# A change to a kernel

A Trainium2 kernel in raw Bass. Each change is traced through the code before it is run; then its result is given, and at the end why.

## The inputs

From the reference program:

~~~python
kernel_name = 'mk_seq_postln_d2_jaxref_r8_ebc5c9'
~~~

The reference program's inputs, by name, type and shape:

~~~text
L0_attn_x: float32 [16, 256, 128]
L0_attn_W_in: float32 [256, 128]
L0_attn_b_in: float32 [256]
L0_attn_conv_w: float32 [256, 1, 4]
L0_attn_conv_b: float32 [256]
L0_attn_W_x: float32 [64, 256]
L0_attn_b_x: float32 [64]
L0_attn_W_dt: float32 [64, 256]
L0_attn_b_dt: float32 [64]
L0_attn_A_log: float32 [64]
L0_attn_D_mat: float32 [64, 256]
L0_attn_W_out: float32 [128, 256]
L0_attn_b_out: float32 [128]
L0_ffn_router_gate: float32 [8, 128]
L0_ffn_w_gate: float32 [8, 512, 128]
L0_ffn_router_up: float32 [8, 128]
L0_ffn_w_up: float32 [8, 512, 128]
L0_ffn_router_down: float32 [8, 512]
L0_ffn_w_down: float32 [8, 128, 512]
L1_attn_ln_gamma: float32 [128]
L1_attn_ln_beta: float32 [128]
L1_attn_W_in: float32 [512, 128]
L1_attn_conv_w: float32 [256, 1, 4]
L1_attn_conv_b: float32 [256]
L1_attn_W_out: float32 [128, 256]
L1_attn_A: float32 [16, 16]
L1_attn_Bm: float32 [16, 256]
L1_attn_Cm: float32 [16, 256]
L1_ffn_Wqkv: float32 [6, 128, 3072]
L1_ffn_q_scale: float32 [6, 64]
L1_ffn_k_scale: float32 [6, 64]
L1_ffn_Wo: float32 [6, 1024, 128]
L1_ffn_ln_g: float32 [6, 128]
L1_ffn_ln_b: float32 [6, 128]
L1_ffn_W1: float32 [6, 128, 682]
L1_ffn_b1: float32 [6, 682]
L1_ffn_W2: float32 [6, 341, 128]
L1_ffn_b2: float32 [6, 128]
~~~

## The kernel

This version passes the check below. Parts that the changes do not touch are left out, as marked.

~~~python
from contextlib import ExitStack
import numpy as np
import concourse.bass as bass
from concourse import mybir
F32 = mybir.dt.float32
BF16 = mybir.dt.bfloat16
I32 = mybir.dt.int32
U32 = mybir.dt.uint32
ALU = mybir.AluOpType
ACT = mybir.ActivationFunctionType
AX = mybir.AxisListType
NSEQ, L, D, P = 16, 256, 128, 128
T = L // P
DI = 256
CI = DI // P
TAPS = 4
S0, S1 = 64, 16
NE, FI = 8, 512
CF = FI // P
DEPTH, HEADS, HD, WIN = 6, 16, 64, 32
NW = L // WIN
NG = 4
KEYS = 2 * WIN
HALF = D // 2
HC = 3
EPS = 1e-5
ROUNDS = 3
RS = 1 + 4 * ROUNDS
VRS = 3 + 3 * ROUNDS
MAGIC = float(0x5F3759DF)
class Steps:
    def __init__(self, ctx, nc, name, steps):
        self.sem = ctx.enter_context(nc.semaphore(name))
        self.index, k = {}, 0
        for s in steps.split():
            s, _, m = s.partition("*")
            k += int(m or 1)
            self.index[s] = k
        self.per = k
    def passed(self, n):
        return n * self.per
    def at(self, step, n, back=0):
        return n * self.per + (self.index[step] - back)
def later(n):
    return not isinstance(n, int) or n > 0
def each_sequence(eng, body):
    body(0)
    with eng.Fori(1, NSEQ) as s:
        body(s)
def at_rest(eng):
    eng.nop(nofuse=True)
def newton_rsqrt(eng, st, n, step, y, var, h, t):
    def own(k):
        count = st.at(step, n, RS - k)
        if not isinstance(count, int) or count > 0:
            eng.wait_ge(st.sem, count)
            at_rest(eng)
# ... lines 58 to 70 left out
    def own(k):
        v.wait_ge(st.sem, st.at(step, n, VRS - k))
# ... lines 73 to 84 left out
def layernorm_stats(v, st, n, src, stats, mv, step_in):
    for t in range(T):
        v.bn_stats(stats[:, t, :], src(t)).then_inc(st.sem, 1)
    v.wait_ge(st.sem, st.at(step_in + "bn", n))
    at_rest(v)
    for t in range(T):
        v.bn_aggr(mv[:, t, :], stats[:, t, :]).then_inc(st.sem, 1)
def rsqrt_seed(v, st, n, pre, var, bits):
    v.tensor_scalar(bits, var, 1, None, ALU.logical_shift_right).then_inc(st.sem, 1)
    v.wait_ge(st.sem, st.at(pre + "sh", n))
    v.tensor_scalar(bits, bits, -1.0, MAGIC, ALU.mult, ALU.add).then_inc(st.sem, 1)
def program(nc, I, out):
    top = ExitStack()
    with top:
        X = top.enter_context(nc.sbuf_tensor("X", [P, NSEQ, T, D], F32))
        ident = top.enter_context(nc.sbuf_tensor("ident", [P, P], F32))
# ... lines 101 to 104 left out
def tools(nc):
    ctx = ExitStack()
    def sb(name, shape, dt=F32):
        return ctx.enter_context(nc.sbuf_tensor(name, shape, dt))
    def ps(name, shape, dt=F32):
        return ctx.enter_context(nc.psum_tensor(name, shape, dt))
    return ctx, sb, ps
def ssm_phase(nc, I, X, ident):
    ctx, sb, ps = tools(nc)
    with ctx:
# ... lines 115 to 152 left out
        loaded = ctx.enter_context(nc.semaphore("a_loaded"))
        xl = ctx.enter_context(nc.semaphore("a_xl"))
        pset = ctx.enter_context(nc.semaphore("a_pset"))
        vset = ctx.enter_context(nc.semaphore("a_vset"))
        aset = ctx.enter_context(nc.semaphore("a_aset"))
        gset = ctx.enter_context(nc.semaphore("a_gset"))
        pe = Steps(ctx, nc, "a_pe", "xt u y")
        va = Steps(ctx, nc, "a_va", "pre rel wx om dbx scan res bn*2 ag*2 ve sh sd out*2")
        aa = Steps(ctx, nc, "a_aa", "xpad abs exp ln dA")
        ga = Steps(ctx, nc, "a_ga", f"stage rs*{RS}")
        LOADS = 11
        block = ctx.enter_context(nc.Block())
        @block.sync
        def _(e):
            for dst, src in [(ident[:, :], I["ident"]), (win[:, :, :], I["a_win"]), (wxd[:, :, :], I["a_wxd"]),
                             (cw[:, :, :], I["a_cw"]), (bias_in[:, :, :], I["a_bias_in"]), (svec[:, :], I["a_svec"]),
                             (dmt[:, :, :], I["a_dmt"]), (wot[:, :, :], I["a_wot"]), (bout[:, :], I["a_bout"]),
                             (ind[:, :], I["ind"]), (ones[:, :], I["ones"])]:
                e.dma_start(dst, src).then_inc(loaded, 16)
            e.dma_start(X[:, :, :, :], I["x"]).then_inc(xl, 16)
# ... lines 173 to 176 left out
            def sequence(s):
                if later(s):
                    e.wait_ge(pe.sem, pe.passed(s))
                at_rest(e)
                e.tensor_copy(xst[:, 0, :], X[:, s, :, :].rearrange("p t d -> p (t d)")).then_inc(ga.sem, 1)
                e.wait_ge(va.sem, va.at("sd", s))
                at_rest(e)
                newton_rsqrt(e, ga, s, "rs", y[:, :], ve[:, :], h[:, :], tt[:, :])
# ... lines 185 to 285 left out
def moe_phase(nc, I, X, ident):
    ctx, sb, ps = tools(nc)
    with ctx:
# ... lines 289 to 323 left out
        loaded = ctx.enter_context(nc.semaphore("b_loaded"))
        route = "mx*{0} ix*{0} xf df sm p0 p1 oh*{0} o2*{0} cb"
        pr_ = Steps(ctx, nc, "b_pe_r", f"xt lg ct*{2 * NE}")
        vr = Steps(ctx, nc, "b_dve_r", "lc " + route.format(2 * T) + f" xc*{T * 2 * NE}")
        ar = Steps(ctx, nc, "b_act_r", f"xT ex ctc*{2 * NE}")
        gr = Steps(ctx, nc, "b_pool_r", "st")
        pm_ = Steps(ctx, nc, "b_pe_m", "g*2 u ld d0 d1")
        vm = Steps(ctx, nc, "b_dve_m", "gu lc " + route.format(T) + f" acc0*{NE} acc1*{NE} bn*2 ag*2 ve nw*{VRS} out*2")
        am_ = Steps(ctx, nc, "b_act_m", "sig*2 ex")
        LOADS = 6
        block = ctx.enter_context(nc.Block())
        def passes(run, eng):
            run((0, 0), None)
            run((1, 1), (0, 0))
            with eng.Fori(0, (NSEQ - 2) // 2) as i:
                for p in range(2):
                    n = 2 * i + (2 + p)
                    run((n, p), (n - 1, 1 - p))
            run(None, (NSEQ - 1, 1))
        @block.sync
        def _(e):
            for dst, src in [(rgu[:, :], I["b_rgu"]), (iota[:, :], I["iota"]), (rd[:, :, :], I["b_rd"]),
                             (wg[:, :, :], I["b_wg"]), (wu[:, :, :], I["b_wu"]), (wd[:, :, :], I["b_wd"])]:
                e.dma_start(dst, src).then_inc(loaded, 16)
        @block.gpsimd
        def _(e):
            def run(R, M):
                if R:
                    n, p = R
                    if not isinstance(n, int) or n >= 2:
                        e.wait_ge(vm.sem, vm.at("acc1", n - 2))
                        at_rest(e)
                    e.tensor_copy(xst[p][:, :], X[:, n, :, :].rearrange("p t d -> p (t d)")).then_inc(gr.sem, 1)
            passes(run, e)
# ... lines 358 to 388 left out
            def run(R, M):
                if R:
                    n, p = R
                    e.wait_ge(pr_.sem, pr_.at("lg", n))
                    e.tensor_copy(lg[:, 0:2 * T, :], pm[1][:, 0:2 * T * NE].rearrange("p (j n) -> p j n", n=NE))\
                        .then_inc(vr.sem, 1)
                    top2(vr, ar, n, 0, 2 * T)
                    for x in range(2 * NE):
                        for t in range(T):
                            j = 2 * t + x // NE
                            e.tensor_scalar(xc[:, t, x, :], xst[p][:, t * D:(t + 1) * D], cb[:, j, x % NE:x % NE + 1],
                                            None, ALU.mult).then_inc(vr.sem, 1)
                if M:
                    m, p = M
                    e.wait_ge(am_.sem, am_.at("sig", m))
                    e.wait_ge(pm_.sem, pm_.at("u", m))
                    e.tensor_tensor(it[:, :, :].rearrange("p c l -> p (c l)"), pu[:, :], sig[:, :], ALU.mult).then_inc(vm.sem, 1)
                    e.wait_ge(pm_.sem, pm_.at("ld", m))
                    e.tensor_copy(lg[:, 2 * T:3 * T, :], pm[1][:, 0:T * NE].rearrange("p (j n) -> p j n", n=NE))\
                        .then_inc(vm.sem, 1)
                    top2(vm, am_, m, 2 * T, 3 * T)
                    for t in range(T):
                        e.wait_ge(pm_.sem, pm_.at(f"d{t}", m))
                        for x in range(NE):
                            if x:
                                e.wait_ge(vm.sem, vm.at(f"acc{t}", m, NE - x))
                            e.scalar_tensor_tensor(acc[:, t, :], pdown[t][:, x * D:(x + 1) * D], cb[:, 2 * T + t, x:x + 1],
                                                   acc[:, t, :] if x else xst[p][:, t * D:(t + 1) * D],
                                                   ALU.mult, ALU.add).then_inc(vm.sem, 1)
                    e.wait_ge(vm.sem, vm.at("acc1", m))
                    layernorm_stats(e, vm, m, lambda t: acc[:, t, :], stats, mv, "")
                    e.wait_ge(vm.sem, vm.at("ag", m))
                    e.tensor_scalar(ve[:, :], mv[:, :, 1], EPS, None, ALU.add).then_inc(vm.sem, 1)
                    vector_rsqrt(e, vm, m, "nw", y[:, :], ve[:, :], h[:, :], tt[:, :])
                    e.wait_ge(vm.sem, vm.at("nw", m))
                    for t in range(T):
                        e.tensor_scalar(X[:, m, t, :], acc[:, t, :], mv[:, t, 0:1], y[:, t:t + 1], ALU.subtract, ALU.mult)\
                            .then_inc(vm.sem, 1)
# ... lines 427 to 429 left out
            def run(R, M):
                if R:
                    n, p = R
                    e.wait_ge(pr_.sem, pr_.at("xt", n))
                    e.activation(xT[:, :], pm[0][:, 0:L], ACT.Copy).then_inc(ar.sem, 1)
                    e.wait_ge(vr.sem, vr.at("df", n))
                    e.activation(ex[:, 0:2 * T], df[:, 0:2 * T], ACT.Exp).then_inc(ar.sem, 1)
                if M:
                    m, q = M
                    for j in range(2):
                        e.wait_ge(pm_.sem, pm_.at("g", m, 1 - j))
                        if j == 0 and later(m):
                            e.wait_ge(vm.sem, vm.at("gu", m - 1))
                        e.activation(sig[:, j * 512:(j + 1) * 512], pg[:, j * 512:(j + 1) * 512], ACT.Silu).then_inc(am_.sem, 1)
                if R:
                    for x in range(2 * NE):
                        e.wait_ge(pr_.sem, pr_.at("ct", n, 2 * NE - 1 - x))
                        e.activation(xcT[p][:, x, :], pm[x % 2][:, 0:L], ACT.Copy).then_inc(ar.sem, 1)
                if M:
                    e.wait_ge(vm.sem, vm.at("df", m))
                    e.activation(ex[:, 2 * T:3 * T], df[:, 2 * T:3 * T], ACT.Exp).then_inc(am_.sem, 1)
            passes(run, e)
        @block.tensor
        def _(e):
            e.wait_ge(loaded, 16 * LOADS)
            def run(R, M):
# ... lines 456 to 464 left out
                def r_lg():
                    if R:
                        n, p = R
                        e.wait_ge(ar.sem, ar.at("xT", n))
                        if not isinstance(n, int) or n >= 2:
                            e.wait_ge(vm.sem, vm.at("lc", n - 2))
                        for t in range(T):
# ... lines 472 to 538 left out
def ssm2_phase(nc, I, X, ident):
    ctx, sb, ps = tools(nc)
    NK = 8
    with ctx:
# ... lines 543 to 563 left out
        y = sb("c_y", [P, 2, T])
        h = sb("c_h", [P, T])
        tt = sb("c_t", [P, T])
        px = ps("c_px", [P, 512])
# ... lines 568 to 572 left out
        loaded = ctx.enter_context(nc.semaphore("c_loaded"))
        vset = ctx.enter_context(nc.semaphore("c_vset"))
        pset = ctx.enter_context(nc.semaphore("c_pset"))
        gset = ctx.enter_context(nc.semaphore("c_gset"))
        pe = Steps(ctx, nc, "c_pe", f"xt v conv z dbl*{NK} k y")
        va = Steps(ctx, nc, "c_va", f"Ibn*2 Iag*2 Ive Ish Isd xh*2 v0 hd*{NK} ad*{NK} kc ky res bn*2 ag*2 ve sh sd out*2"
                   .replace(f"hd*{NK} ad*{NK}", " ".join(f"hd{k} ad{k}" for k in range(NK))))
        aa = Steps(ctx, nc, "c_aa", "xn sg*2 sz")
        ga = Steps(ctx, nc, "c_ga", f"Irs*{RS} rs*{RS}")
        LOADS = 9
        block = ctx.enter_context(nc.Block())
        @block.sync
        def _(e):
            for dst, src in [(winT[:, :], I["c_winT"]), (winu[:, :, :], I["c_winu"]),
                             (cwb[:, :, :], I["c_cw"].to_broadcast([P, TAPS, DI])),
                             (cvb[:, :], I["c_cvb"]), (gb[:, :], I["c_gb"]), (wot[:, :, :], I["c_wot"]),
                             (am[:, 0, :, :], I["c_am"]), (bmT[:, :, :], I["c_bmT"]), (cm[:, :], I["c_cm"])]:
                e.dma_start(dst, src).then_inc(loaded, 16)
# ... lines 591 to 705 left out
def transformer_phase(nc, I, X, ident, out):
    ctx, sb, ps = tools(nc)
    ORDER = [1, 3, 5, 7, 0, 2, 4, 6]
    N = HEADS * HD
    with ctx:
        X0 = sb("X0", [P, NSEQ, T, D])
        wqkv = sb("wqkv", [P, 3 * N])
        wo = sb("wo", [P, N // P, D])
# ... lines 714 to 726 left out
        sq = [sb(f"sq{i}", [P, N]) for i in range(2)]
        n2 = sb("n2", [P, 2, HEADS])
        nh = sb("nh", [P, 2, HEADS])
        nt = sb("nt", [P, 2, HEADS])
        rn = sb("rn", [P, 2, HEADS])
        qk = [sb(f"qk{i}", [P, HEADS, HD]) for i in range(4)]
        m2 = [sb(f"m2_{i}", [P, HEADS, HD]) for i in range(2)]
        rot = [sb(f"rot{i}", [P, N]) for i in range(2)]
        qT = [sb(f"qT{i}", [P, N // P, L]) for i in range(2)]
        kT = [sb(f"kT{i}", [P, N // P, WIN + L]) for i in range(2)]
        V = [sb(f"V{i}", [P, T, 2, N]) for i in range(2)]
        mx = sb("mx", [P, NG, NW])
        sm = sb("sm", [P, NG, NW])
        rc = sb("rc", [P, NG, NW])
        E = [sb(f"E{i}", [P, NW * KEYS]) for i in range(2)]
        PT = [sb(f"PT{i}", [P, NW * KEYS]) for i in range(2)]
        oT = sb("oT", [P, N // P, L])
        yin = sb("yin", [P, L])
        ys = sb("ys", [P, L + 1])
        stats = sb("stats", [P, T, 6])
        mv = sb("mv", [P, T, 2])
        ve = sb("ve", [P, T])
        yr = sb("yr", [P, T])
        yh = sb("yh", [P, T])
        yt = sb("yt", [P, T])
        xh = sb("xh", [P, T, D])
        xnT = sb("xnT", [P, L])
        gl = sb("gl", [P, HC, L])
        hh = sb("hh", [P, HC, L])
        fst = sb("fst", [P, NSEQ * T, 6])
        fmv = sb("fmv", [P, NSEQ * T, 2])
        fv = [sb(f"fv{i}", [P, NSEQ * T]) for i in range(4)]
        pQ = ps("pQ", [P, N])
        pM = [ps("pM0", [P, 512]), ps("pM1", [P, 512])]
        pC = ps("pC", [P, 512])
        pS = ps("pS", [P, NW * KEYS])
        pT = ps("pT", [P, 512])
        pO = ps("pO", [P, 512])
        pOV = [x[:, 0:L].rearrange("p (c t k) -> p c t k", c=2, t=T) for x in (pO, pT)]
        sem = {k: ctx.enter_context(nc.semaphore(k)) for k in
               ("const_loaded", "wqkv_loaded", "wo_loaded", "mlp_loaded", "rows_loaded", "v_setup", "g_setup",
                "tables", "v_shifted", "end_v", "stored")}
        root = Steps(ctx, nc, "end_g", f"rs*{RS}")
        PM = "v0a v0b tr0a tr0b tr1a tr1b v1a v1b tr2a tr2b tr3a tr3b"
        pa = Steps(ctx, nc, "pe_a", "xt qk0 v0a v0b qk1 qk2 qk3 tr0a tr0b tr1a tr1b v1a v1b tr2a tr2b tr3a tr3b")
        sa = Steps(ctx, nc, "act_a", "xs*2 sq0 cp0 v0a v0b sq1 cp1 sq2 cp2 sq3 cp3 tr0a tr0b tr1a tr1b v1a v1b "
                   "tr2a tr2b tr3a tr3b")
        va = Steps(ctx, nc, "dve_a", "rd0 rd1 mn0 r0sh r0sd qn0 qn1 cs0 sn0*2 cs1 sn1*2 rd2 rd3 mn1 r1sh r1sd "
                   "qn2 cs2 sn2*2 qn3 cs3 sn3*2")
        ga = Steps(ctx, nc, "pool_a", f"st rt0*{RS} ad0 ad1 rt1*{RS} ad2 ad3")
        pb = Steps(ctx, nc, "pe_b", "s0 pt0 s1 pv0 pt1 s2 pv1 pt2 s3 pv2 pt3 pv3 wo")
        sb_ = Steps(ctx, nc, "act_b", "ex0 pt0 ex1 ov0*2 pt1 ex2 ov1*2 pt2 ex3 ov2*2 pt3 ov3*2")
        vb = Steps(ctx, nc, "dve_b", " ".join(f"mx{g} su{g} sm{g} rc{g} no{g}" for g in range(4)) + " xa")
        pc = Steps(ctx, nc, "pe_c", "xt back xn h0 h1 h2 w2")
        sc = Steps(ctx, nc, "act_c", "sh*2 xn ge0 ge1 ge2")
        vc = Steps(ctx, nc, "dve_c", "bn*2 ag*2 ve sh sd xh*2 hid0 hid1 hid2 add")
        gc = Steps(ctx, nc, "pool_c", f"st rs*{RS}")
        block = ctx.enter_context(nc.Block())
        layer0 = {}
        def passes(run, eng):
            def one(n, s, l=None, lb=None, lc=None, ln=None):
                s, p = s if isinstance(s, tuple) else (s, s % 2)
                run((n, s, p, l), (n - 1, (s - 1) % NSEQ if isinstance(s, int) else s - 1, 1 - p, lb),
                    (n - 2, (s - 2) % NSEQ if isinstance(s, int) else s - 2, p, lc), (n + 1, None, 1 - p, ln))
            def middle(n0):
                with eng.Fori(0, (NSEQ - 6) // 2) as i:
                    for p in range(2):
                        s = 2 * i + (4 + p)
                        one(s if n0 is None else n0 + s, (s, p))
            layer0["now"] = True
            run(None, None, None, (0, 0, 0, 0))
            run((0, 0, 0, 0), None, None, (1, 1, 1, None))
            run((1, 1, 1, None), (0, 0, 0, 0), None, (2, 2, 0, None))
            one(2, 2, lc=0)
            one(3, 3)
            middle(None)
            one(NSEQ - 2, NSEQ - 2)
            layer0["now"] = False
            with eng.Fori(1, DEPTH) as l:
                n0 = l * NSEQ
                one(n0 - 1, NSEQ - 1, ln=l)
                one(n0, 0, l=l)
                one(n0 + 1, 1, lb=l)
                one(n0 + 2, 2, lc=l)
                one(n0 + 3, 3)
                middle(n0)
                one(n0 + (NSEQ - 2), NSEQ - 2)
            last = DEPTH * NSEQ
            run((last - 1, NSEQ - 1, 1, None), (last - 2, NSEQ - 2, 0, None), (last - 3, NSEQ - 3, 1, None), None)
            run(None, (last - 1, NSEQ - 1, 1, None), (last - 2, NSEQ - 2, 0, None), None)
            run(None, None, (last - 1, NSEQ - 1, 1, None), None)
        @block.sync
        def _(e):
            for dst, src in [(tab[:, :, :, :], I["tab"]), (mask[:, :], I["mask"]), (ones[:, :], I["ones"])]:
                e.dma_start(dst, src).then_inc(sem["const_loaded"], 16)
            def load(l, which):
                if which == "a":
                    e.dma_start(rows[:, :, :], I["rows"][l, :, :, :].to_broadcast([P, 4, HD])).then_inc(sem["rows_loaded"], 16)
                    e.dma_start(wqkv[:, :], I["wqkv"][l, :, :]).then_inc(sem["wqkv_loaded"], 16)
                elif which == "b":
                    e.dma_start(wo[:, :, :], I["wo"][l, :, :, :]).then_inc(sem["wo_loaded"], 16)
                else:
                    e.dma_start(w1[:, :, :], I["w1"][l, :, :, :]).then_inc(sem["mlp_loaded"], 16)
                    e.dma_start(w2[:, :, :], I["w2"][l, :, :, :]).then_inc(sem["mlp_loaded"], 16)
                    e.dma_start(vec[:, :], I["vec"][l, :, :]).then_inc(sem["mlp_loaded"], 16)
                    e.dma_start(b2[:, :], I["b2"][l, :, :]).then_inc(sem["mlp_loaded"], 16)
            def run(A, B, C, nxt):
                if A and A[3] is not None:
                    if later(A[0]):
                        e.wait_ge(sem["tables"], A[3] * 4 * T)
                        e.wait_ge(pa.sem, pa.at("v1b", A[0] - 1))
                    load(A[3], "a")
                if B and B[3] is not None:
                    if later(B[0]):
                        e.wait_ge(pb.sem, pb.at("wo", B[0] - 1))
                    load(B[3], "b")
                if C and C[3] is not None:
                    if later(C[0]):
                        e.wait_ge(pc.sem, pc.at("w2", C[0] - 1))
                    load(C[3], "c")
                if A:
                    n, s, par, l = A
                    if not layer0["now"] or not isinstance(n, int) or n >= 2:
                        e.wait_ge(pb.sem, pb.at("pv3", n - 2))
                    v, w = V[par][:, :, 0, :], V[par][:, :, 1, :]
                    e.wait_ge(sa.sem, sa.at("v0b", n))
                    e.dma_start(w[WIN:P, 0, :], v[0:P - WIN, 0, :]).then_inc(sem["v_shifted"], 16)
                    e.dma_start(w[0:WIN, 1, :], v[P - WIN:P, 0, :]).then_inc(sem["v_shifted"], 16)
                    e.wait_ge(sa.sem, sa.at("v1b", n))
                    e.dma_start(w[WIN:P, 1, :], v[0:P - WIN, 1, :]).then_inc(sem["v_shifted"], 16)
            passes(run, e)
            e.wait_ge(sem["end_v"], 4 + 3 * NSEQ * T)
            e.dma_start(out, X[:, :, :, :]).then_inc(sem["stored"], 16)
            e.wait_ge(sem["stored"], 16)
        @block.gpsimd
        def _(e):
            e.memset(xs[:, 0:WIN + 1], 0.0).then_inc(sem["g_setup"], 1)
            e.memset(ys[:, 0:1], 0.0).then_inc(sem["g_setup"], 1)
            for i in range(2):
                e.memset(kT[i][:, :, 0:WIN], 0.0).then_inc(sem["g_setup"], 1)
                e.memset(V[i][0:WIN, 0, 1, :], 0.0).then_inc(sem["g_setup"], 1)
            def run(A, B, C, nxt):
                if A:
                    n, s, par, l = A
                    if not layer0["now"]:
                        e.wait_ge(vc.sem, vc.at("add", n - NSEQ))
                    if later(n):
                        e.wait_ge(pa.sem, pa.at("xt", n - 1))
                    at_rest(e)
                    e.tensor_copy(xin[:, :], X[:, s, :, :].rearrange("p t d -> p (t d)")).then_inc(ga.sem, 1)
                if C:
                    n, s, par, l = C
                    e.wait_ge(vb.sem, vb.at("xa", n))
                    if later(n):
                        e.wait_ge(pc.sem, pc.at("xt", n - 1))
                    at_rest(e)
                    e.tensor_copy(yin[:, :], X[:, s, :, :].rearrange("p t d -> p (t d)")).then_inc(gc.sem, 1)
                def add(u):
                    if A:
                        n = A[0]
                        e.wait_ge(va.sem, va.at(f"sn{u}", n))
                        at_rest(e)
                        e.tensor_tensor(rot[u % 2][:, :], rot[u % 2][:, :], m2[u % 2][:, :, :].rearrange("p h d -> p (h d)"),
                                        ALU.add).then_inc(ga.sem, 1)
                def roots(t):
                    if A:
                        n = A[0]
                        e.wait_ge(va.sem, va.at(f"r{t}sd", n))
                        at_rest(e)
                        newton_rsqrt(e, ga, n, f"rt{t}", rn[:, :, :], n2[:, :, :], nh[:, :, :], nt[:, :, :])
                roots(0)
                if C:
                    e.wait_ge(vc.sem, vc.at("sd", C[0]))
                    at_rest(e)
                    newton_rsqrt(e, gc, C[0], "rs", yr[:, :], ve[:, :], yh[:, :], yt[:, :])
                add(0)
                add(1)
                roots(1)
                add(2)
                add(3)
            passes(run, e)
            e.wait_ge(sem["end_v"], 4 + 2 * NSEQ * T)
            at_rest(e)
            newton_rsqrt(e, root, 0, "rs", *(fv[i][:, :] for i in (2, 3, 0, 1)))
        @block.vector
        def _(e):
            e.wait_ge(sem["const_loaded"], 48)
            e.tensor_copy(maskb[:, :], mask[:, :]).then_inc(sem["v_setup"], 1)
            e.tensor_copy(identb[:, :], ident[:, :]).then_inc(sem["v_setup"], 1)
            e.tensor_copy(X0[:, :, :, :], X[:, :, :, :]).then_inc(sem["v_setup"], 1)
            e.wait_ge(sem["v_setup"], 3)
            def wide(a, shape):
                return a.to_broadcast(shape)
            def run(A, B, C, nxt):
                if A:
                    n, s, par, l = A
                    if l is not None:
                        e.wait_ge(sem["rows_loaded"], 16 * (l + 1))
                        if later(n):
# ... lines 926 to 931 left out
                def ev(g):
                    return E[g % 2][:, :].rearrange("p (w k) -> p w k", k=KEYS)
                def less_max(g):
                    if B:
                        b = B[0]
                        e.wait_ge(pb.sem, pb.at(f"s{g}", b))
                        e.tensor_reduce(mx[:, g, :], sv, AX.X, ALU.max).then_inc(vb.sem, 1)
                        e.wait_ge(vb.sem, vb.at(f"mx{g}", b))
                        e.tensor_tensor(ev(g), sv, wide(mx[:, g, :].unsqueeze(2), [P, NW, KEYS]), ALU.subtract).then_inc(vb.sem, 1)
                def by_sum(g):
                    if B:
                        b = B[0]
                        e.wait_ge(sb_.sem, sb_.at(f"ex{g}", b))
                        e.tensor_reduce(sm[:, g, :], ev(g), AX.X, ALU.add).then_inc(vb.sem, 1)
                        e.wait_ge(vb.sem, vb.at(f"sm{g}", b))
                        e.reciprocal(rc[:, g, :], sm[:, g, :]).then_inc(vb.sem, 1)
                        e.wait_ge(vb.sem, vb.at(f"rc{g}", b))
                        e.tensor_tensor(ev(g), ev(g), wide(rc[:, g, :].unsqueeze(2), [P, NW, KEYS]), ALU.mult).then_inc(vb.sem, 1)
                def norm2(u, A=A):
                    if A:
                        n = A[0]
                        e.wait_ge(sa.sem, sa.at(f"sq{u}", n))
                        e.tensor_reduce(n2[:, u % 2, :], sq[u % 2][:, :].rearrange("p (h d) -> p h d", d=HD), AX.X, ALU.add)\
                            .then_inc(va.sem, 1)
                def roots(t):
                    if A:
                        n = A[0]
                        e.wait_ge(va.sem, va.at(f"rd{2 * t + 1}", n))
                        e.tensor_scalar(n2[:, :, :], n2[:, :, :], 1e-24, None, ALU.max).then_inc(va.sem, 1)
                        e.wait_ge(va.sem, va.at(f"mn{t}", n))
                        rsqrt_seed(e, va, n, f"r{t}", n2[:, :, :].bitcast(I32), rn[:, :, :].bitcast(I32))
                def unit(u):
                    if A:
                        n = A[0]
                        e.wait_ge(sa.sem, sa.at(f"cp{u}", n))
                        e.wait_ge(ga.sem, ga.at(f"rt{u // 2}", n))
                        e.tensor_tensor(qk[u][:, :, :], qk[u][:, :, :],
                                        wide(rn[:, u % 2, :].unsqueeze(2), [P, HEADS, HD]), ALU.mult).then_inc(va.sem, 1)
                def rotate(u):
                    if A:
                        n = A[0]
                        t, w = u // 2, u % 2
                        e.wait_ge(va.sem, va.at(f"qn{u}", n))
                        if u >= 2:
                            e.wait_ge(pa.sem, pa.at(f"tr{u - 2}b", n))
                        elif later(n):
                            e.wait_ge(pa.sem, pa.at(f"tr{u + 2}b", n - 1))
                        e.tensor_tensor(rot[u % 2][:, :].rearrange("p (h d) -> p h d", d=HD), qk[u][:, :, :],
                                        wide(tabl[:, t, 2 * w, :].unsqueeze(1), [P, HEADS, HD]), ALU.mult).then_inc(va.sem, 1)
                        for a, b_ in ((0, HD // 2), (HD // 2, 0)):
                            e.tensor_tensor(m2[u % 2][:, :, a:a + HD // 2], qk[u][:, :, b_:b_ + HD // 2],
                                            wide(tabl[:, t, 2 * w + 1, a:a + HD // 2].unsqueeze(1), [P, HEADS, HD // 2]),
                                            ALU.mult).then_inc(va.sem, 1)
                def hid(j):
                    if C:
                        e.wait_ge(sc.sem, sc.at(f"ge{j}", C[0]))
                        e.scalar_tensor_tensor(hh[:, j, :], pC[:, 0:L], vec[:, 2 + j:3 + j], gl[:, j, :], ALU.add, ALU.mult)\
                            .then_inc(vc.sem, 1)
                def stats_c():
                    if C:
                        c = C[0]
                        e.wait_ge(pc.sem, pc.at("back", c))
                        layernorm_stats(e, vc, c, lambda t: pC[:, L + t * P:L + (t + 1) * P], stats, mv, "")
                        e.wait_ge(vc.sem, vc.at("ag", c))
                        e.tensor_scalar(ve[:, :], mv[:, :, 1], EPS, None, ALU.add).then_inc(vc.sem, 1)
                        e.wait_ge(vc.sem, vc.at("ve", c))
                        rsqrt_seed(e, vc, c, "", ve[:, :].bitcast(I32), yr[:, :].bitcast(I32))
                def normal_c():
                    if C:
                        e.wait_ge(gc.sem, gc.at("rs", C[0]))
                        for t in range(T):
                            e.tensor_scalar(xh[:, t, :], pC[:, L + t * P:L + (t + 1) * P], mv[:, t, 0:1], yr[:, t:t + 1],
                                            ALU.subtract, ALU.mult).then_inc(vc.sem, 1)
                less_max(0)
                by_sum(0)
                norm2(1)
                less_max(1)
                roots(0)
                by_sum(1)
                stats_c()
                unit(0)
                unit(1)
                rotate(0)
                less_max(2)
                normal_c()
                rotate(1)
                by_sum(2)
                norm2(2)
                norm2(3)
                roots(1)
                less_max(3)
                by_sum(3)
                hid(0)
                unit(2)
                rotate(2)
                hid(1)
                unit(3)
                rotate(3)
                hid(2)
                if C:
                    e.wait_ge(pc.sem, pc.at("w2", C[0]))
                    xv = X[:, C[1], :, :].rearrange("p t d -> p (t d)")
                    e.tensor_tensor(xv, xv, pC[:, 0:L], ALU.add).then_inc(vc.sem, 1)
                norm2(0, nxt)
                if B:
                    e.wait_ge(pb.sem, pb.at("wo", B[0]))
                    xv = X[:, B[1], :, :].rearrange("p t d -> p (t d)")
                    e.tensor_tensor(xv, xv, pT[:, 0:L], ALU.add).then_inc(vb.sem, 1)
            passes(run, e)
            ev = sem["end_v"]
            NT = NSEQ * T
            e.wait_ge(vc.sem, vc.at("add", DEPTH * NSEQ - 1))
            e.tensor_tensor(X0[:, :, :, :], X0[:, :, :, :], X[:, :, :, :], ALU.add).then_inc(ev, 1)
            e.wait_ge(ev, 1)
            xf = X0[:, :, :, :].rearrange("p s t d -> p (s t) d")
            for t in range(NT):
                e.bn_stats(fst[:, t, :], xf[:, t, :]).then_inc(ev, 1)
            e.wait_ge(ev, 1 + NT)
            for t in range(NT):
                e.bn_aggr(fmv[:, t, :], fst[:, t, :]).then_inc(ev, 1)
            e.wait_ge(ev, 1 + 2 * NT)
            e.tensor_scalar(fv[3][:, :], fmv[:, :, 1], EPS, None, ALU.add).then_inc(ev, 1)
            e.wait_ge(ev, 2 + 2 * NT)
            e.tensor_scalar(fv[2][:, :].bitcast(I32), fv[3][:, :].bitcast(I32), 1, None, ALU.logical_shift_right).then_inc(ev, 1)
            e.wait_ge(ev, 3 + 2 * NT)
            e.tensor_scalar(fv[2][:, :].bitcast(I32), fv[2][:, :].bitcast(I32), -1.0, MAGIC, ALU.mult, ALU.add).then_inc(ev, 1)
            e.wait_ge(root.sem, RS)
            xo = X[:, :, :, :].rearrange("p s t d -> p (s t) d")
            for t in range(NT):
                e.tensor_scalar(xo[:, t, :], xf[:, t, :], fmv[:, t, 0:1], fv[2][:, t:t + 1], ALU.subtract, ALU.mult).then_inc(ev, 1)
        @block.scalar
        def _(e):
            e.wait_ge(sem["g_setup"], 6)
            def run(A, B, C, nxt):
                def copy_m(kind, u):
                    if A:
                        n, s, par, l = A
                        for i, half in enumerate("ab"):
                            if kind == "v" and i == 0 and u == 0 and (not layer0["now"] or not isinstance(n, int) or n >= 2):
                                e.wait_ge(sem["v_shifted"], 48 * (n - 1))
                                e.wait_ge(pb.sem, pb.at("pv3", n - 2))
                            e.wait_ge(pa.sem, pa.at(f"{kind}{u}{half}", n))
                            if kind == "v":
                                dst, src = V[par][:, u, 0, i * 512:(i + 1) * 512], pM[i][:, :]
                            else:
                                t, w = u // 2, u % 2
                                buf, off = (kT[par], WIN) if w else (qT[par], 0)
                                dst = buf[:, 4 * i:4 * i + 4, off + t * P:off + (t + 1) * P]
                                src = pM[i][:, :].rearrange("p (c t) -> p c t", c=4)
                            e.activation(dst, src, ACT.Copy).then_inc(sa.sem, 1)
                def squares(u, A=A):
                    if A:
                        n = A[0]
                        e.wait_ge(pa.sem, pa.at(f"qk{u}", n))
                        if u >= 2:
                            e.wait_ge(va.sem, va.at(f"rd{u - 2}", n))
                        elif later(n):
                            e.wait_ge(va.sem, va.at(f"rd{u + 2}", n - 1))
                        e.activation(sq[u % 2][:, :], pQ[:, :], ACT.Square).then_inc(sa.sem, 1)
                        if later(n):
                            e.wait_ge(va.sem, va.at(f"sn{u}", n - 1))
                        e.activation(qk[u][:, :, :].rearrange("p h d -> p (h d)"), pQ[:, :], ACT.Copy).then_inc(sa.sem, 1)
                def exps(g):
                    if B:
                        e.wait_ge(vb.sem, vb.at(f"su{g}", B[0]))
                        e.activation(E[g % 2][:, :], E[g % 2][:, :], ACT.Exp, scale=8.0).then_inc(sb_.sem, 1)
                def copy_b(g):
                    if B:
                        e.wait_ge(pb.sem, pb.at(f"pt{g}", B[0]))
                        e.activation(PT[g % 2][:, :], pT[:, :], ACT.Copy).then_inc(sb_.sem, 1)
                def copy_o(g):
                    if B:
                        e.wait_ge(pb.sem, pb.at(f"pv{g}", B[0]))
                        for i in range(2):
                            e.activation(oT[:, 2 * g:2 * g + 2, :].rearrange("p c (t k) -> p c t k", t=T)[:, :, :, KEYS * i:KEYS * (i + 1)],
                                         pOV[i], ACT.Copy).then_inc(sb_.sem, 1)
                def gelu(j):
                    if C:
                        e.wait_ge(pc.sem, pc.at(f"h{j}", C[0]))
                        e.activation(gl[:, j, :], pC[:, L:2 * L], ACT.Gelu, bias=vec[:, 2 + HC + j:3 + HC + j]).then_inc(sc.sem, 1)
                exps(0)
                copy_m("v", 0)
                if C:
                    e.wait_ge(pc.sem, pc.at("xt", C[0]))
                    e.activation(ys[0:HALF, 0:L], pC[0:HALF, 0:L], ACT.Copy).then_inc(sc.sem, 1)
                    e.activation(ys[HALF:P, 1:L + 1], pC[HALF:P, 0:L], ACT.Copy).then_inc(sc.sem, 1)
                squares(1)
                copy_b(0)
                exps(1)
                squares(2)
                copy_o(0)
                copy_b(1)
                exps(2)
                squares(3)
                copy_o(1)
                copy_m("tr", 0)
                if C:
                    if C[3] is not None:
                        e.wait_ge(sem["mlp_loaded"], 64 * (C[3] + 1))
                    e.wait_ge(pc.sem, pc.at("xn", C[0]))
                    e.activation(xnT[:, :], pC[:, 0:L], ACT.Identity, bias=vec[:, 1:2], scale=vec[:, 0:1]).then_inc(sc.sem, 1)
                copy_b(2)
                exps(3)
                copy_m("tr", 1)
                gelu(0)
                copy_m("v", 1)
                copy_o(2)
                gelu(1)
                copy_m("tr", 2)
                copy_b(3)
                gelu(2)
                copy_o(3)
                copy_m("tr", 3)
                if nxt:
                    e.wait_ge(pa.sem, pa.at("xt", nxt[0]))
                    e.activation(xs[0:HALF, WIN:WIN + L], pM[0][0:HALF, 0:L], ACT.Copy).then_inc(sa.sem, 1)
                    e.activation(xs[HALF:P, WIN + 1:WIN + L + 1], pM[0][HALF:P, 0:L], ACT.Copy).then_inc(sa.sem, 1)
                squares(0, nxt)
            passes(run, e)
        @block.tensor
        def _(e):
            e.wait_ge(sem["v_setup"], 3)
            e.wait_ge(sem["g_setup"], 6)
            before = {}
            prev = ["tr3a", "tr3b"]
            for name in ["xt"] + PM.split():
                i = 0 if name == "xt" or name[-1] == "a" else 1
                before[name] = prev[i]
                prev[i] = "xs" if name == "xt" else name
            def run(A, B, C, nxt):
                def bank_free(n, name):
                    back = before[name]
                    first = name == "xt" or name == "v0b"
                    if not first:
                        e.wait_ge(sa.sem, sa.at(back, n))
                    elif later(n):
                        e.wait_ge(sa.sem, sa.at(back, n - 1))
                def a_xt(A):
                    if not A:
                        return
                    n, s, par, l = A
                    e.wait_ge(ga.sem, ga.at("st", n))
                    bank_free(n, "xt")
                    for t in range(T):
                        m = e.transpose(pM[0][:, t * P:(t + 1) * P], xin[:, t * P:(t + 1) * P], ident[:, :])
                    m.then_inc(pa.sem, 1)
                def a_qk(u, A=A):
                    if not A:
                        return
                    n, s, par, l = A
                    t, w = u // 2, u % 2
                    if u == 0:
                        if l is not None:
                            e.wait_ge(sem["wqkv_loaded"], 16 * (l + 1))
                        e.wait_ge(sa.sem, sa.at("xs", n))
                    if u:
                        e.wait_ge(sa.sem, sa.at(f"cp{u - 1}", n))
                    for i in range(2):
                        m = e.matmul(pQ[:, i * 512:(i + 1) * 512], xs[:, WIN + t * P:WIN + (t + 1) * P],
                                     wqkv[:, w * N + i * 512:w * N + (i + 1) * 512], start=True, stop=True)
                    m.then_inc(pa.sem, 1)
                def a_v(u):
                    if not A:
                        return
                    n, s, par, l = A
                    o = WIN + u * P
                    for i, half in enumerate("ab"):
                        bank_free(n, f"v{u}{half}")
                        e.matmul(pM[i][:, :], xs[:, o:o + P], wqkv[:, 2 * N + i * 512:2 * N + (i + 1) * 512],
                                 start=True, stop=True).then_inc(pa.sem, 1)
                def a_tr(u):
                    if not A:
                        return
                    n, s, par, l = A
                    e.wait_ge(ga.sem, ga.at(f"ad{u}", n))
                    for i, half in enumerate("ab"):
                        bank_free(n, f"tr{u}{half}")
                        for c in range(4):
                            m = e.transpose(pM[i][:, c * P:(c + 1) * P], rot[u % 2][:, (4 * i + c) * P:(4 * i + c + 1) * P], ident[:, :])
                        m.then_inc(pa.sem, 1)
                def b_s(g):
                    if not B:
                        return
                    b, s, par, l = B
                    if g == 0:
                        e.wait_ge(sa.sem, sa.at("tr3b", b))
                        e.wait_ge(sem["v_shifted"], 48 * (b + 1))
                    if g or later(b):
                        e.wait_ge(vb.sem, vb.at(f"su{g - 1}", b) if g else vb.at("su3", b - 1))
                    e.matmul(pS[:, :], identb[:, :], maskb[:, :], start=True, stop=False, skip_group_check=True)
                    for i, w in enumerate(ORDER):
                        for j in range(4):
                            h = 4 * g + j
                            r = HD * (h % 2)
                            m = e.matmul(pS[32 * j:32 * j + 32, i * KEYS:(i + 1) * KEYS], qT[par][r:r + HD, h // 2, WIN * w:WIN * (w + 1)],
                                         kT[par][r:r + HD, h // 2, WIN * w:WIN * (w + 2)], start=False, stop=(i == NW - 1),
                                         skip_group_check=True, tile_position=(r, 32 * j))
                    m.then_inc(pb.sem, 1)
                def b_pt(g):
                    if not B:
                        return
                    b = B[0]
                    e.wait_ge(vb.sem, vb.at(f"no{g}", b))
                    if g:
                        e.wait_ge(sb_.sem, sb_.at(f"ov{g - 1}", b))
                    elif later(b):
                        e.wait_ge(vb.sem, vb.at("xa", b - 1))
                    for i in range(4):
                        m = e.transpose(pT[:, i * P:(i + 1) * P], E[g % 2][:, i * P:(i + 1) * P], ident[:, :])
                    m.then_inc(pb.sem, 1)
                def b_pv(g):
                    if not B:
                        return
                    b, s, par, l = B
                    e.wait_ge(sb_.sem, sb_.at(f"pt{g}", b))
                    at_rest(e)
                    for i, w in enumerate(ORDER):
                        r = KEYS * (i % 2)
                        for j in range(4):
                            h = 4 * g + j
                            c = HD * (j % 2)
                            m = e.matmul(pOV[i % 2][c:c + HD, j // 2, w // 4, WIN * (w % 2):WIN * (w % 2 + 1)], V[par][r:r + KEYS, w // 4, 1 - w % 2, h * HD:(h + 1) * HD],
                                         PT[g % 2][r:r + KEYS, (i // 2) * P + 32 * j:(i // 2) * P + 32 * j + 32],
                                         start=True, stop=True, tile_position=(r, c))
                    m.then_inc(pb.sem, 1)
                def b_wo():
                    if not B:
                        return
                    b, s, par, l = B
                    if l is not None:
                        e.wait_ge(sem["wo_loaded"], 16 * (l + 1))
                    e.wait_ge(sb_.sem, sb_.at("ov3", b))
                    for t in range(T):
                        for c in range(N // P):
                            m = e.matmul(pT[:, t * P:(t + 1) * P], oT[:, c, t * P:(t + 1) * P], wo[:, c, :], start=c == 0, stop=c == N // P - 1)
                    m.then_inc(pb.sem, 1)
                def c_xt():
                    if not C:
                        return
                    c, s, par, l = C
                    e.wait_ge(gc.sem, gc.at("st", c))
                    if later(c):
                        e.wait_ge(vc.sem, vc.at("add", c - 1))
                    for t in range(T):
                        m = e.transpose(pC[:, t * P:(t + 1) * P], yin[:, t * P:(t + 1) * P], ident[:, :])
                    m.then_inc(pc.sem, 1)
                def c_back():
                    if not C:
                        return
                    c = C[0]
                    e.wait_ge(sc.sem, sc.at("sh", c))
                    for t in range(T):
                        m = e.transpose(pC[:, L + t * P:L + (t + 1) * P], ys[:, t * P:(t + 1) * P], ident[:, :])
                    m.then_inc(pc.sem, 1)
                def c_xn():
                    if not C:
                        return
                    c = C[0]
                    e.wait_ge(vc.sem, vc.at("xh", c))
                    for t in range(T):
                        m = e.transpose(pC[:, t * P:(t + 1) * P], xh[:, t, :], ident[:, :])
                    m.then_inc(pc.sem, 1)
                def c_h(j):
                    if not C:
                        return
                    c, s, par, l = C
                    if j == 0:
                        if l is not None:
                            e.wait_ge(sem["mlp_loaded"], 64 * (l + 1))
                        e.wait_ge(sc.sem, sc.at("xn", c))
                    else:
                        e.wait_ge(vc.sem, vc.at(f"hid{j - 1}", c))
                    e.matmul(pC[:, 0:L], w1[:, j, :], xnT[:, :], start=True, stop=True)
                    e.matmul(pC[:, L:2 * L], w1[:, HC + j, :], xnT[:, :], start=True, stop=True).then_inc(pc.sem, 1)
                def c_w2():
                    if not C:
                        return
                    c = C[0]
                    e.wait_ge(vc.sem, vc.at("hid2", c))
                    for t in range(T):
                        for j in range(HC):
                            e.matmul(pC[:, t * P:(t + 1) * P], hh[:, j, t * P:(t + 1) * P], w2[:, j, :], start=j == 0, stop=False)
                        m = e.matmul(pC[:, t * P:(t + 1) * P], ones[:, :], b2[:, :], start=False, stop=True)
                    m.then_inc(pc.sem, 1)
                b_s(0)
                a_v(0)
                c_xt()
                a_qk(1)
                c_back()
                b_pt(0)
                b_s(1)
                a_qk(2)
                b_pv(0)
                a_qk(3)
                b_pt(1)
                b_s(2)
                b_pv(1)
                a_tr(0)
                c_xn()
                b_pt(2)
                b_s(3)
                a_tr(1)
                c_h(0)
                b_pv(2)
                a_v(1)
                b_pt(3)
                c_h(1)
                a_tr(2)
                b_pv(3)
                c_h(2)
                a_tr(3)
                a_xt(nxt)
                c_w2()
                a_qk(0, nxt)
                b_wo()
            passes(run, e)
def layout(i):
    f = np.float32
    def rows(a, inner=P):
        return a.reshape(a.shape[0] // inner, inner, *a.shape[1:]).swapaxes(0, 1)
    a = {}
    g = lambda k: np.asarray(i[k])
    a["x"] = g("L0_attn_x").reshape(NSEQ, T, P, D).transpose(2, 0, 1, 3)
    a["a_win"] = rows(g("L0_attn_W_in"))
    a["a_wxd"] = rows(np.concatenate([g("L0_attn_W_dt").T, g("L0_attn_W_x").T], 1))
    a["a_cw"] = rows(g("L0_attn_conv_w")[:, 0, :])
    a["a_bias_in"] = rows(np.stack([g("L0_attn_b_in"), g("L0_attn_conv_b")], 1))
    a["a_svec"] = np.stack([g("L0_attn_b_dt"), g("L0_attn_b_x"), g("L0_attn_A_log")], 1)
    a["a_dmt"] = rows(g("L0_attn_D_mat").T)
    a["a_wot"] = rows(g("L0_attn_W_out").T)
    a["a_bout"] = g("L0_attn_b_out")[None]
    a["b_wg"] = g("L0_ffn_w_gate").transpose(2, 0, 1)
    a["b_wu"] = g("L0_ffn_w_up").transpose(2, 0, 1)
    a["b_wd"] = rows(g("L0_ffn_w_down").transpose(2, 0, 1).reshape(FI, NE * D))
    a["b_rgu"] = np.concatenate([g("L0_ffn_router_gate").T, g("L0_ffn_router_up").T], 1)
    a["b_rd"] = rows(g("L0_ffn_router_down").T)
    a["c_winT"] = g("L1_attn_W_in").T
    a["c_winu"] = rows(g("L1_attn_W_in")[0:DI])
    a["c_cw"] = g("L1_attn_conv_w")[:, 0, :].T[None]
    a["c_cvb"] = g("L1_attn_conv_b").reshape(CI, P).T
    a["c_gb"] = np.stack([g("L1_attn_ln_gamma"), g("L1_attn_ln_beta")], 1)
    a["c_wot"] = rows(g("L1_attn_W_out").T)
    a["c_am"] = np.stack([g("L1_attn_A"), g("L1_attn_A").T], 1)
    a["c_bmT"] = rows(g("L1_attn_Bm").T)
    a["c_cm"] = g("L1_attn_Cm")
    a["wqkv"] = g("L1_ffn_Wqkv")
    a["wo"] = g("L1_ffn_Wo").reshape(DEPTH, HEADS * HD // P, P, D).transpose(0, 2, 1, 3)
    m = g("L1_ffn_W2").shape[1]
    w1 = np.zeros((DEPTH, D, 2, HC * P), f)
    w1[:, :, :, :m] = g("L1_ffn_W1").reshape(DEPTH, D, 2, m)
    a["w1"] = w1.reshape(DEPTH, D, 2 * HC, P)
    w2 = np.zeros((DEPTH, HC * P, D), f)
    w2[:, :m] = g("L1_ffn_W2")
    a["w2"] = w2.reshape(DEPTH, HC, P, D).transpose(0, 2, 1, 3)
    b1 = np.zeros((DEPTH, 2, HC * P), f)
    b1[:, :, :m] = g("L1_ffn_b1").reshape(DEPTH, 2, m)
    a["vec"] = np.concatenate([np.stack([g("L1_ffn_ln_g"), g("L1_ffn_ln_b")], 2),
                               b1.reshape(DEPTH, 2 * HC, P).transpose(0, 2, 1)], 2)
    a["b2"] = g("L1_ffn_b2")[:, None]
    q, k = g("L1_ffn_q_scale"), g("L1_ffn_k_scale")
    swap = lambda v: np.concatenate([v[:, HD // 2:], v[:, :HD // 2]], 1)
    a["rows"] = np.stack([q, swap(q), k, swap(k)], 1)[:, None]
    a["ident"] = np.eye(P, dtype=f)
    a["ones"] = np.ones((1, P), f)
    a["iota"] = np.tile(np.arange(NE, dtype=f), (P, 1))
# ... lines 1397 to 1412 left out
    a["mask"] = np.tile(mask.reshape(WIN, NW * KEYS), (4, 1)).astype(f)
    return {k: np.ascontiguousarray(v) for k, v in a.items()}
def kernel(**inputs):
# ... lines 1416 to 1419 left out
    I = {k: nc.dram_tensor("in_" + k, v.shape, mybir.dt.from_np(v.dtype), kind="ExternalInput").ap() for k, v in arrays.items()}
    out = nc.dram_tensor("out", (P, NSEQ, T, D), F32, kind="ExternalOutput").ap()
    program(nc, I, out)
    r = _run(nc, [{"in_" + k: v for k, v in arrays.items()}], core_ids=[0])
    return r.results[0]["out"].transpose(1, 2, 0, 3).reshape(NSEQ, L, D)
~~~

## The check

Each version is built for the chip and then run in the instruction-level simulator with its race detector on. The run must end, and the outputs must be finite and agree with the reference within bounds. A version can fail by a data race, a semaphore race, a deadlock, NaN or inf, wrong values, a read of memory that it has not written, or a refusal by the build. The simulator fills memory that was never written with NaN and refuses most reads of bytes that still belong to an earlier tile.

## Change 1, to the kernel above

~~~diff
--- before.py
+++ after.py
@@ -771,11 +771,11 @@
         pa = Steps(ctx, nc, "pe_a", "xt qk0 v0a v0b qk1 qk2 qk3 tr0a tr0b tr1a tr1b v1a v1b tr2a tr2b tr3a tr3b")
         sa = Steps(ctx, nc, "act_a", "xs*2 sq0 cp0 v0a v0b sq1 cp1 sq2 cp2 sq3 cp3 tr0a tr0b tr1a tr1b v1a v1b "
                    "tr2a tr2b tr3a tr3b")
-        va = Steps(ctx, nc, "dve_a", "rd0 rd1 mn0 r0sh r0sd qn0 qn1 cs0 sn0*2 cs1 sn1*2 rd2 rd3 mn1 r1sh r1sd "
+        va = Steps(ctx, nc, "dve_a", "rd0 rd1 mn0 r0sh r0sd qn0 cs0 sn0*2 qn1 cs1 sn1*2 rd2 rd3 mn1 r1sh r1sd "
                    "qn2 cs2 sn2*2 qn3 cs3 sn3*2")
         ga = Steps(ctx, nc, "pool_a", f"st rt0*{RS} ad0 ad1 rt1*{RS} ad2 ad3")
         pb = Steps(ctx, nc, "pe_b", "s0 pt0 s1 pv0 pt1 s2 pv1 pt2 s3 pv2 pt3 pv3 wo")
-        sb_ = Steps(ctx, nc, "act_b", "ex0 pt0 ex1 ov0*2 pt1 ex2 ov1*2 pt2 ex3 ov2*2 pt3 ov3*2")
+        sb_ = Steps(ctx, nc, "act_b", "ex0 pt0 ex1 ov0*2 pt1 ex2 ov1*2 pt2 ov2*2 ex3 pt3 ov3*2")
         vb = Steps(ctx, nc, "dve_b", " ".join(f"mx{g} su{g} sm{g} rc{g} no{g}" for g in range(4)) + " xa")
         pc = Steps(ctx, nc, "pe_c", "xt back xn h0 h1 h2 w2")
         sc = Steps(ctx, nc, "act_c", "sh*2 xn ge0 ge1 ge2")
@@ -868,8 +868,6 @@
             def run(A, B, C, nxt):
                 if A:
                     n, s, par, l = A
-                    if not layer0["now"]:
-                        e.wait_ge(vc.sem, vc.at("add", n - NSEQ))
                     if later(n):
                         e.wait_ge(pa.sem, pa.at("xt", n - 1))
                     at_rest(e)
@@ -1010,12 +1008,12 @@
                 by_sum(1)
                 stats_c()
                 unit(0)
-                unit(1)
                 rotate(0)
                 less_max(2)
                 normal_c()
+                by_sum(2)
+                unit(1)
                 rotate(1)
-                by_sum(2)
                 norm2(2)
                 norm2(3)
                 roots(1)
@@ -1026,17 +1024,17 @@
                 rotate(2)
                 hid(1)
                 unit(3)
+                hid(2)
                 rotate(3)
-                hid(2)
                 if C:
                     e.wait_ge(pc.sem, pc.at("w2", C[0]))
                     xv = X[:, C[1], :, :].rearrange("p t d -> p (t d)")
                     e.tensor_tensor(xv, xv, pC[:, 0:L], ALU.add).then_inc(vc.sem, 1)
-                norm2(0, nxt)
                 if B:
                     e.wait_ge(pb.sem, pb.at("wo", B[0]))
                     xv = X[:, B[1], :, :].rearrange("p t d -> p (t d)")
                     e.tensor_tensor(xv, xv, pT[:, 0:L], ALU.add).then_inc(vb.sem, 1)
+                norm2(0, nxt)
             passes(run, e)
             ev = sem["end_v"]
             NT = NSEQ * T
@@ -1120,9 +1118,9 @@
                 exps(1)
                 squares(2)
                 copy_o(0)
+                squares(3)
                 copy_b(1)
                 exps(2)
-                squares(3)
                 copy_o(1)
                 copy_m("tr", 0)
                 if C:
@@ -1131,16 +1129,16 @@
                     e.wait_ge(pc.sem, pc.at("xn", C[0]))
                     e.activation(xnT[:, :], pC[:, 0:L], ACT.Identity, bias=vec[:, 1:2], scale=vec[:, 0:1]).then_inc(sc.sem, 1)
                 copy_b(2)
+                copy_o(2)
+                copy_m("tr", 1)
                 exps(3)
-                copy_m("tr", 1)
                 gelu(0)
                 copy_m("v", 1)
-                copy_o(2)
+                copy_b(3)
                 gelu(1)
+                copy_o(3)
+                gelu(2)
                 copy_m("tr", 2)
-                copy_b(3)
-                gelu(2)
-                copy_o(3)
                 copy_m("tr", 3)
                 if nxt:
                     e.wait_ge(pa.sem, pa.at("xt", nxt[0]))
@@ -1330,20 +1328,20 @@
                 c_xn()
                 b_pt(2)
                 b_s(3)
+                b_pv(2)
+                c_h(0)
                 a_tr(1)
-                c_h(0)
-                b_pv(2)
                 a_v(1)
                 b_pt(3)
                 c_h(1)
-                a_tr(2)
                 b_pv(3)
                 c_h(2)
+                a_tr(2)
+                c_w2()
+                b_wo()
                 a_tr(3)
                 a_xt(nxt)
-                c_w2()
                 a_qk(0, nxt)
-                b_wo()
             passes(run, e)
 def layout(i):
     f = np.float32
~~~

### Trace

1. Hunks, in order.
 - `va`: `qn1` moves behind `sn0*2`. `sb_`: `ov2*2` moves before `ex3`.
 - gpsimd: the wait on `vc` "add" at n-16 before the read of X into `xin` is removed.
 - vector: `by_sum(2)` then `unit(1)` now stand after `normal_c()`; `hid(2)` stands before `rotate(3)`; `norm2(0, nxt)` comes after the `xa` add.
 - scalar: `squares(3)` before `copy_b(1)`; `copy_o(2)` and tr1 before `exps(3)`; `copy_b(3)`, gelu1, `copy_o(3)`, gelu2, then tr2.
 - tensor: `b_pv(2)`, `c_h(0)`, `a_tr(1)`; later `b_pv(3)`, `c_h(2)`, `a_tr(2)`, `c_w2`, `b_wo`, `a_tr(3)`, `a_xt`, `a_qk(0)`.

2. Do the step tables match emission? Vector emits rd1, mn0, seeds, qn0, cs0, sn0, qn1, cs1, sn1, rd2, rd3, and so on, with rd0 last for the next n: this equals `va`. Scalar emits ex0 pt0 ex1 ov0 pt1 ex2 ov1 pt2 ov2 ex3 pt3 ov3: equal to `sb_`. Its `sa` order v0, sq1..3, tr0, tr1, v1, tr2, tr3, xs, sq0 is unchanged; so are `pa`, `pb`, `pc`, `sc` and `vc`. Counts stay exact.

3. Is the removed wait needed? At n=16, `xin` reads X[0], last written by add(0). In the gpsimd run with A=15, C=13, the queue already passed `e.wait_ge(vc.sem, vc.at("sd", C[0]))`. With `vc` per = 13 (bn2 ag2 ve sh sd xh2 hid3 add), that is 13*13+7 = 176; add(0) is 13. For n=40 it is sd(37)=488 against add(24)=325; for n=95, sd(92)=1203 against add(79)=1040. The same semaphore is already higher, so the read is ordered. The `xa` write of that sequence precedes its add, and C's `xa` wait covers it too.

4. Can the new orders block? Steady trip. PE runs s0, v0, xt, qk1, back, pt0, s1, qk2, pv0, qk3. Scalar's `squares(3)` needs qk3, rd1 and the old sn3. qk3 needs cp2, and rd1 needs sq1, all earlier. pt1 then follows from no1, copy_b(1) follows pt1, and ex2 follows su2, issued before `normal_c`.

5. Middle: `by_sum(2)` needs ex2, whose predecessors do not need `unit(1)`. pt2 needs no2 and ov1; scalar reaches copy_b(2) through tr0 (ad0 from rotate(0)) and xn (xh from normal_c). pv2 needs that copy, h0 needs xn, tr1 needs ad1 from rotate(1), which waits for qn1 from `unit(1)` and the old tr3b. `copy_o(2)` and the tr1 copy then pass. su3 needs s3 and roots(1), which needs rd3 from sq3, already done. ex3, no3, pt3 follow.

6. Tail: ge0 feeds hid0, then h1. copy_b(3) lets pv3 go after h1; gelu1, copy_o(3) follow. hid1 needs ge1 and unit(2)/rotate(2), which need rt1 and tr0b. h2 waits hid1; gelu2 waits h2; hid2 waits ge2, with nothing from rotate(3). tr2 needs ad2, w2 needs hid2, wo needs ov3. rotate(3) needs tr1b; ad3, tr3, xt, xs, qk0, sq0, then rd0. Vector's w2 and wo waits precede rd0 just as PE issues them. No cycle.

7. Do first and last trips differ? The first run has only nxt: xt, xs, qk0, sq0, rd0. The final runs drop A, then B, only removing waits. Sync's load of `wqkv` needs v1b of n-1 and tables, both before qk0 of nxt; `wo` needs the previous trip's wo. Closed.

8. pO, pT and PT: pv3 overwrites what `copy_o(2)` read, and waits `sb_` pt3, behind ov2. pt3 waits ov2 before pT. PT[1] is rewritten after pt3, behind pv1. `b_wo` waits ov3, and the next pt0 waits xa.

9. Banks pM and pC: `before` keeps the order v0, tr0, tr1, v1, tr2, tr3, still the PE order. h1 waits hid0, which waited ge0; w2 waits hid2. The Trainium skill's PSUM page asks for guarding by bank, and these waits do so. pv2 directly behind s3 uses pO/pT against pS, with `at_rest` kept.

10. SBUF reuse: roots(1) writes `rn` after `unit(1)` on the same queue, with mn1 waited; n2[0] is rewritten after `unit(0)` waited rt0. rotate(3) waits tr1b, hence ad1 has read m2[1] and PE has read rot[1]. sq[1] waits rd1; qk[3] waits sn3 of n-1. `unit` to `rotate` is guarded by qn.

11. Lines 926 to 931 (tables and `sv`) and `newton_rsqrt` are partly unseen and untouched; no moved step passes the table rebuild.

12. No fault was found. The riskiest access is the X read into `xin` without its wait, closed by gpsimd's earlier wait on `vc` "sd". The forecast is a pass.

Verdict before the run: it passes the check (chance of passing: 93 in 100).

### Result

The version passed the check.

## Why change 1 passed

A near version failed with a data race:

~~~text
RaceCondition: Single-core race (core 0)
READ(E1) without proper synchronization with prior op WRITE(E1) which is DVE instruction #2661, but this READ is only synchronized with DVE instructions through #2660.
Prior Instruction I-7166 : DVE TensorTensor wait:S[dve_b]>=16 out=[dt.float32@E1_set:[[512, 128], [1, 512]]] in=[dt.float32@pS_set:[[512, 128], [1, 512]], dt.float32@mx_set+24:[[32, 128], [1, 8], [0, 64]]] op=AluOpType.subtract  update:S[dve_b]++1
Current Instruction I-7168 : DVE TensorReduce wait:S[act_b]>=11 out=[dt.float32@sm_set+24:[[32, 128], [1, 8]]] in=[dt.float32@E1_set:[[512, 128], [64, 8], [1, 64]]] op=AluOpType.add axis=AxisListType.X  update:S[dve_b]++1
~~~

From that version to this one:

~~~diff
--- before.py
+++ after.py
@@ -776,5 +776,5 @@
         ga = Steps(ctx, nc, "pool_a", f"st rt0*{RS} ad0 ad1 rt1*{RS} ad2 ad3")
         pb = Steps(ctx, nc, "pe_b", "s0 pt0 s1 pv0 pt1 s2 pv1 pt2 s3 pv2 pt3 pv3 wo")
-        sb_ = Steps(ctx, nc, "act_b", "ex0 pt0 ex1 ov0*2 pt1 ex2 ov1*2 pt2 ex3 ov2*2 pt3 ov3*2")
+        sb_ = Steps(ctx, nc, "act_b", "ex0 pt0 ex1 ov0*2 pt1 ex2 ov1*2 pt2 ov2*2 ex3 pt3 ov3*2")
         vb = Steps(ctx, nc, "dve_b", " ".join(f"mx{g} su{g} sm{g} rc{g} no{g}" for g in range(4)) + " xa")
         pc = Steps(ctx, nc, "pe_c", "xt back xn h0 h1 h2 w2")
~~~

The place that could most easily break is the `act_b` table, because the scalar queue now issues `copy_o(2)` before `exps(3)`. The changed table, "pt2 ov2*2 ex3 pt3 ov3*2", gives pt2 = 10, ov2 = 12, ex3 = 13, pt3 = 14 and ov3 = 16. These are the increments in the order issued. In the first trip the wait `sb_.at("ex3", b)` is therefore for 13, which only the finished Exp reaches. That Exp waited for su3, `dve_b` 17, so `by_sum(3)` reads E[1] after both the subtract and the Exp.

The near version kept "ex3 ov2*2", so its wait was for 11. The first of the two ov2 copies meets that, before Exp is issued. The message shows this pair: the subtract with `wait:S[dve_b]>=16` writes E1, and the reduce with `wait:S[act_b]>=11` reads it, synchronised with DVE only through #2660. The missing link is the Exp's wait on su3.

The deciding rule comes from the code: `Steps` turns a name into a count, so the table must list increments in issue order. The Trainium skill's VectorE page adds that program order alone does not make a same-engine read after write safe. The removed gpsimd wait is also covered, by the earlier wait for `vc` "sd". The pass settles nothing about the chip, which was not run.

The trace in hindsight. The forecast was right. Step 2 decided it: it set the emitted `act_b` order against the new string and found them equal. It gave no counts and did not follow ex3 = 13 into `by_sum(3)`, the wait the near version got wrong. Step 3 recounts correctly: `vc` has 13 increments per sequence, and 176 against 13, 488 against 325 and 1203 against 1040 all hold. In steps 5, 6 and 8 the absence of a wait cycle and the safe reuse of pT, pO and PT follow from printed waits. Step 7 on "tables" and step 11 rested partly on left-out lines. The simulator pass settles both for this program there; on a chip they were not run.

To carry over. When work is reordered on an engine whose waits use named cumulative counts, recount that engine's table against its issue order. Then check that each consumer's number can be met only once its own producer has finished.
